# A change to a kernel

A Trainium2 kernel in raw Bass. Each change is traced through the code before it is run; then its result is given, and at the end why.

## The inputs

From the reference program:

~~~python
kernel_name = 'mk_prb_d1_jaxref_r8_040e68'
_drawn_inputs = setup_inputs
def setup_inputs(seed: int=0):
    np.random.seed(seed)
    _w = jnp.asarray
    def _L0_attn_setup():
        import jax, jax.numpy as jnp
        import numpy as np
        from jax import lax
        B, L, H = (2, 128, 256)
        E, N, TR, K = (512, 16, 128, 4)
        key = jax.random.key(seed)
        ks = jax.random.split(key, 10)
        s = lambda d: 1.0 / np.sqrt(d)
        return {'input_states': jax.random.normal(ks[0], (B, L, H), jnp.float32), 'W_in': jax.random.normal(ks[1], (H, 2 * E), jnp.float32) * s(H), 'conv_kernel': jax.random.normal(ks[2], (E, 1, K), jnp.float32) * s(K), 'conv_bias': jax.random.normal(ks[3], (E,), jnp.float32) * 0.01, 'W_x': jax.random.normal(ks[4], (E, TR + 2 * N), jnp.float32) * s(E), 'W_dt': jax.random.normal(ks[5], (TR, E), jnp.float32) * s(TR), 'b_dt': jax.random.normal(ks[6], (E,), jnp.float32) * 0.01, 'W_out': jax.random.normal(ks[7], (E, H), jnp.float32) * s(E), 'A_log': jax.random.uniform(ks[8], (E, N), jnp.float32, 0.0, 2.0), 'D': jax.random.normal(ks[9], (E,), jnp.float32)}
    _L0_attn_in = _L0_attn_setup()
    def _L0_ffn_setup():
        import jax, jax.numpy as jnp
        import numpy as np
        B, S, H, E, K, I = (2, 128, 256, 32, 8, 96)
        key = jax.random.key(seed)
        ks = jax.random.split(key, 5)
        scaled = lambda k, shp, fan: jax.random.normal(k, shp, jnp.float32) * fan ** (-0.5)
        return {'hidden_states': jax.random.normal(ks[0], (B, S, H), jnp.float32), 'router_w': scaled(ks[1], (E, H), H), 'w_gate': scaled(ks[2], (E, H, I), H), 'w_up': scaled(ks[3], (E, H, I), H), 'w_down': scaled(ks[4], (E, I, H), I)}
    _L0_ffn_in = _L0_ffn_setup()
    _d = {'L0_attn_input_states': _L0_attn_in['input_states'], 'L0_attn_W_in': _L0_attn_in['W_in'], 'L0_attn_conv_kernel': _L0_attn_in['conv_kernel'], 'L0_attn_conv_bias': _L0_attn_in['conv_bias'], 'L0_attn_W_x': _L0_attn_in['W_x'], 'L0_attn_W_dt': _L0_attn_in['W_dt'], 'L0_attn_b_dt': _L0_attn_in['b_dt'], 'L0_attn_W_out': _L0_attn_in['W_out'], 'L0_attn_A_log': _L0_attn_in['A_log'], 'L0_attn_D': _L0_attn_in['D'], 'L0_ffn_router_w': _L0_ffn_in['router_w'], 'L0_ffn_w_gate': _L0_ffn_in['w_gate'], 'L0_ffn_w_up': _L0_ffn_in['w_up'], 'L0_ffn_w_down': _L0_ffn_in['w_down']}
    _x0 = _d['L0_attn_input_states']
    _d['L0_attn_input_states'] = jax.random.normal(jax.random.fold_in(jax.random.key(seed), 1), (16, 256, 256), dtype=_x0.dtype)
    del _x0
    return _d
def setup_inputs(seed=0):
    import zlib
    import numpy as np
    out = dict(_drawn_inputs(seed))
    spreads = {}
    factors = {'L0_attn_conv_bias': 8.0, 'L0_attn_b_dt': 22.201}
    for name, (base, spread) in spreads.items():
        noise = np.random.default_rng([zlib.crc32(name.encode()), seed]).standard_normal(out[name].shape)
        drawn = base * np.exp(spread * noise) if base else spread * noise
        out[name] = jnp.asarray(drawn.astype(out[name].dtype))
    for name, factor in factors.items():
        out[name] = (out[name] * factor).astype(out[name].dtype)
    return out
~~~

## The kernel

This version passes the check below. Parts that the changes do not touch are left out, as marked.

~~~python
from contextlib import ExitStack
import concourse.bass as bass
from concourse import mybir
F32 = mybir.dt.float32
F32R = mybir.dt.float32r
ALU = mybir.AluOpType
ACT = mybir.ActivationFunctionType
AX_X = mybir.AxisListType.X
P = 128
def build(nc, x_d, w_in_d, conv_k_d, conv_b_d, w_x_d, w_dt_d, b_dt_d, w_out_d, a_log_d, d_d,
          router_d, w_gate_d, w_up_d, w_down_d, out_d):
    BLOCKS, T, H = x_d.shape
    E, NS = a_log_d.shape
    TAPS = conv_k_d.shape[2]
    R = w_dt_d.shape[0]
    X, _, U = w_gate_d.shape
    TT, HT, ET = T // P, H // P, E // P
    UT = X * U // P
    PAIRS = UT // 2
# ... lines 20 to 30 stand in the diff
    GATE_STEP = (13, 14)
    BY_SCALAR = [name for name in FRONT if name not in ("xnT", "logits")]
    NF, NA = len(FRONT), len(BY_SCALAR)
# ... lines 34 to 39 stand in the diff
        for t in range(2):
            at = (2 * p + t) * P
            for e in range(at // U, (at + P - 1) // U + 1):
                found.append((t, max(e * U - at, 0), min((e + 1) * U - at, P), e))
        return found
    assert all(len(pieces(p)) == 4 for p in range(PAIRS)) and PAIRS % RING == 0
    with ExitStack() as ctx:
        def sb(name, shape, dtype=F32):
            return ctx.enter_context(nc.sbuf_tensor(name, shape, dtype))
        def pb(name, shape):
            return ctx.enter_context(nc.psum_tensor(name, shape, F32))
        def sem(name):
            return ctx.enter_context(nc.semaphore(name))
        w_gate = [sb(f"w_gate_{x}", [P, HT, UT * P], F32R) for x in ("hi", "lo")]
        w_up = [sb(f"w_up_{x}", [P, HT, UT * P], F32R) for x in ("hi", "lo")]
        w_in = [sb(f"w_in_{x}", [P, HT, 2 * E], F32R) for x in ("hi", "lo")]
        router = [sb(f"router_{x}", [P, HT, X], F32R) for x in ("hi", "lo")]
        w_x = sb("w_x", [P, ET, R + 2 * NS])
        w_dt = sb("w_dt", [P, E])
        w_out = sb("w_out", [P, ET, H])
        ident = sb("ident", [P, P])
        neg_a = sb("neg_a", [P, ET, NS])
        conv_k = sb("conv_k", [P, ET, TAPS])
        conv_b = sb("conv_b", [P, ET])
        b_dt = sb("b_dt", [P, ET])
        d_quarter = sb("d_quarter", [P, ET])
        x_in = sb("x_in", [P, TT, H])
        stats = sb("stats", [P, TT, 6])
        moments = sb("moments", [P, TT, 2])
        var_eps = sb("var_eps", [P, TT])
        minus_half = sb("minus_half", [P, TT])
        eps = sb("eps", [P, TT])
        rstd = sb("rstd", [P, TT])
        xnT = [sb(f"xnT_{x}", [P, 2, HT, T], F32R) for x in ("hi", "lo")]
        lmax = sb("lmax", [P, TT])
        logit = sb("logit", [P, TT, X])
        expl = sb("expl", [P, TT, X])
        top = sb("top", [P, TT, TOPK])
        rest = sb("rest", [P, TT, X])
        topsum = sb("topsum", [P, TT])
        inv = sb("inv", [P, TT])
        rw = logit
        low = sb("low", [P, T])
        rwT = low[0:X, :]
        bcT = sb("bcT", [2 * NS, T])
        c_tok = sb("c_tok", [P, 2, TT, 2 * NS])
        PAD = TAPS - 1
        u2p = sb("u2p", [P, 2, ET, PAD + T])
        hp = u2p
        u2 = u2p[:, :, :, PAD:]
        dt = sb("dt", [P, 2, ET, T])
        conv = dt
        du2 = sb("du2", [P, 2, ET, T])
        tmp = du2
        gate2 = sb("gate2", [P, ET, T])
# ... lines 95 to 109 stand in the diff
        b_dram = nc.dram_tensor("b_dram", [2, NS, T], F32).ap()
        w_small_loaded = sem("w_small_loaded")
        w_front_loaded = sem("w_front_loaded")
        w_late_loaded = sem("w_late_loaded")
        staged = [sem(f"staged{k}") for k in range(len(staging))]
# ... lines 115 to 117 left out
        zeroed = sem("zeroed")
# ... lines 119 to 139 left out
        b_stored = sem("b_stored")
# ... lines 141 to 151 left out
        b_loaded = [sem(f"b_loaded{c}") for c in range(2)]
        rw_loaded = [sem(f"rw_loaded{m}") for m in range(RING)]
        w_down_loaded = [sem(f"w_down_loaded{m}") for m in range(RING)]
        decay_ready = sem("decay_ready")
        b_ready = sem("b_ready")
# ... lines 157 to 170 stand in the diff
        stored = sem("stored")
        def wait_alone(eng, signal, value):
            if not isinstance(value, int):
                eng.wait_ge(started, 1)
            eng.wait_ge(signal, value)
        splits = [(w_in[0][:, k, :], w_in[1][:, k, :], w_in_d[k * P:(k + 1) * P, :]) for k in range(HT)]
        es, us = X // WGROUPS, X // WGROUPS * U
        for g in range(WGROUPS):
            for dst, src in ((w_gate, w_gate_d), (w_up, w_up_d)):
# ... lines 180 to 185 left out
        def staged_part(k):
            return staging[k % len(staging)][:, 0:splits[k][0].shape[1]]
# ... lines 188 to 190 left out
            eng.tensor_tensor(lo, staged_part(k), hi.bitcast(F32), ALU.subtract).then_inc(split[k % 2], 1)
        def wait_split(eng, count):
            for by in split:
                eng.wait_ge(by, count // 2)
        def first_pair(i, p=0):
# ... lines 196 to 201 stand in the diff
            body(0, 0, True, False)
            with eng.Fori(0, (BLOCKS - 2) // 2) as g:
                body(2 * g + 1, 1, False, False)
                body(2 * g + 2, 0, False, False)
            body(BLOCKS - 1, 1, False, True)
        block = ctx.enter_context(nc.Block())
        @block.sync
        def _(sp):
            def tokens(dram, i):
                one = dram[i, :, :] if isinstance(i, int) else dram[bass.ds(i, 1), :, :].rearrange("o t h -> (o t) h")
# ... lines 212 to 214 left out
            def load_rw(q, p):
                for t, lo, hi, e in pieces(p):
                    sp.dma_start(rw_rep[lo:hi, p % RING, t, :], rw_dram[q, e:e + 1, :].broadcast_to([hi - lo, T])).then_inc(rw_loaded[p % RING], 16)
            def load_down(p, tiles=(0, 1)):
                for t in tiles:
                    rows = w_down_d.rearrange("e i h -> (e i) h")[(2 * p + t) * P:(2 * p + t + 1) * P, :]
                    sp.dma_start(w_down[:, p % RING, t, :], rows).then_inc(w_down_loaded[p % RING], 16)
            load_x(0)
            sp.dma_start(router_rows, router_d).then_inc(w_small_loaded, 16)
            sp.dma_start(neg_a[:, :, :], a_log_d.rearrange("(c p) n -> p c n", p=P)).then_inc(w_small_loaded, 16)
# ... lines 225 to 227 left out
            for k, (hi, lo, src) in enumerate(splits):
                m = k % len(staging)
                if k >= len(staging):
                    sp.wait_ge(split[k % 2], (k - len(staging)) // 2 + 1)
# ... lines 232 to 241 left out
            for p in range(RING):
# ... lines 243 to 249 left out
            def residual(i, first):
                if not first:
                    wait_alone(sp, stored, i * 16)
                sp.dma_start(res[:, :, :], tokens(x_d, i)).then_inc(res_loaded, 16)
            def main(i, q, first, last, ahead):
                for p in range(PAIRS):
                    if p + 2 < PAIRS or not last:
                        if not (first and p == 0):
                            sp.wait_ge(pair_ready, i * PAIRS + p)
                        load_rw(q if p + 2 < PAIRS else 1 - q, (p + 2) % PAIRS)
# ... lines 260 to 262 left out
                    if p == 3 and not first:
                        store(i - 1)
                    if p == 5:
                        residual(i, first)
                    if (p + 2 < PAIRS or not last) and not (first and p == 0):
                        sp.wait_ge(pair_used, i * PAIRS + p)
                        load_down((p + 2) % PAIRS, (0,))
                        if p == 9 and not last:
                            sp.wait_ge(rw_stored, (i + 2) * 16)
                        load_down((p + 2) % PAIRS, (1,))
            main(0, 0, True, False, True)
            with sp.Fori(0, (BLOCKS - 2) // 2 - 1) as g:
                main(2 * g + 1, 1, False, False, True)
                main(2 * g + 2, 0, False, False, True)
            main(BLOCKS - 3, 1, False, False, True)
            main(BLOCKS - 2, 0, False, False, False)
            main(BLOCKS - 1, 1, False, True, False)
            store(BLOCKS - 1)
            sp.wait_ge(stored, BLOCKS * 16)
            sp.wait_ge(rw_stored, BLOCKS * 16)
            sp.wait_ge(b_stored, BLOCKS * 16)
        @block.gpsimd
        def _(pool):
            pool.memset(minus_half[:, :], -0.5).then_inc(started, 1)
            pool.memset(eps[:, :], 1e-5).then_inc(started, 1)
            pool.memset(ident[:, :], 0.0).then_inc(zeroed, 1)
            pool.memset(hp[:, :, :, 0:PAD], 0.0).then_inc(zeroed, 1)
            pool.wait_ge(zeroed, 1)
            pool.affine_select(out=ident[:, :], in_=ident[:, :], compare_op=ALU.not_equal, fill=1.0, base=0,
                               pattern=[[-1, P]], channel_multiplier=1).then_inc(ident_ready, 1)
            def norm(i):
                pool.wait_ge(started, 2)
                pool.wait_ge(moments_ready, i + 1)
                pool.tensor_tensor(var_eps[:, :], moments[:, :, 1], eps[:, :], ALU.add).then_inc(var_ready, 1)
                pool.wait_ge(var_ready, i + 1)
                pool.tensor_tensor(rstd[:, :], var_eps[:, :], minus_half[:, :], ALU.pow).then_inc(rstd_ready, 1)
# ... lines 299 to 312 stand in the diff
                pool.wait_ge(rw_loaded[p % RING], (i * (PAIRS // RING) + p // RING + 1) * 4 * 16)
                pool.wait_ge(pair_mul, i * PAIRS + p + 1)
                pool.tensor_tensor(moe[:, p % RING, :, :], moe[:, p % RING, :, :], rw_rep[:, p % RING, :, :], ALU.mult).then_inc(pair_ready, 1)
            def tap_1(i, q):
# ... lines 317 to 323 stand in the diff
                split_lo(pool, k)
                if k == 3:
# ... lines 326 to 343 stand in the diff
                        weigh(i, PAIR_AT.index(s - 1))
                    elif s == 0 and not first:
# ... lines 346 to 353 stand in the diff
        @block.scalar
        def _(act):
            act.wait_ge(w_small_loaded, 6 * 16)
            act.activation(neg_a[:, :, :], neg_a[:, :, :], ACT.Exp).then_inc(a_exp, 1)
            act.wait_ge(router_turned, 1)
            act.activation(router[0][:, :, :], front_ps[:, 0, 0:HT * X].rearrange("p (k e) -> p k e", k=HT), ACT.Copy).then_inc(router_hi, 1)
# ... lines 360 to 378 stand in the diff
                    act.activation(xnT[0][:, q, :, :], front_ps[:, :, :], ACT.Copy).then_inc(xnT_hi, 1)
                elif name in ("hid0", "hid1"):
                    e = 2 * (name == "hid1")
                    if first_pair(i) and name == "hid0":
                        act.wait_ge(zeroed, 2)
                    act.activation(hp[:, q, e:e + 2, PAD:], front_ps[:, :, :], ACT.Copy).then_inc(front_read_a, 1)
                elif name == "weightsT":
                    act.activation(rwT, front_ps[0:X, 0, :], ACT.Copy).then_inc(front_read_a, 1)
                    act.wait_ge(front_read_a, read_a(i, name))
                    act.dma_start(rw_dram[q, :, :], rwT).then_inc(rw_stored, 16)
                elif name == "low":
                    act.wait_ge(rw_stored, (i + 1) * 16)
                    act.activation(low[:, :], front_ps[:, 0, :], ACT.Copy, scale=0.5)
                    if not first_pair(i):
                        act.wait_ge(b_stored, i * 16)
                    act.activation(bcT[:, :], front_ps[0:2 * NS, 1, :], ACT.Copy, scale=0.5).then_inc(front_read_a, 1)
                    act.wait_ge(front_read_a, read_a(i, name))
                    act.dma_start(b_dram[q, :, :], bcT[0:NS, :]).then_inc(b_stored, 16)
                elif name == "C":
                    act.activation(c_tok[:, q, :, :], front_ps[:, 0, 0:TT * 2 * NS].rearrange("p (t n) -> p t n", t=TT),
                                   ACT.Copy, scale=0.25).then_inc(front_read_a, 1)
                elif name in ("dt0", "dt1"):
                    e = 2 * (name == "dt1")
                    for j in range(2):
                        last = act.activation(conv[:, q, e + j, :], front_ps[:, j, :], ACT.Identity, bias=b_dt[:, e + j:e + j + 1])
                    last.then_inc(front_read_a, 1)
# ... lines 405 to 411 stand in the diff
                act.activation(expl[:, :, :], logit[:, :, :], ACT.Exp).then_inc(expl_ready, 1)
            def conv_first(i, q):
                act.wait_ge(front_read_a, read_a(i, "hid1"))
                for e in range(ET):
                    act.activation(tmp[:, q, e, :], hp[:, q, e, 1:1 + T], ACT.Copy, scale=conv_k[:, e, 1:2])
                for e in range(ET):
                    last = act.activation(conv[:, q, e, :], hp[:, q, e, 0:T], ACT.Identity, bias=conv_b[:, e:e + 1], scale=conv_k[:, e, 0:1])
                last.then_inc(z_ready, 1)
            def conv_silu(i, q):
                act.wait_ge(conv_step, i * 3 + 3)
                act.activation(tmp[:, q, :, :], conv[:, q, :, :], ACT.Tanh, scale=0.5).then_inc(conv_tanh, 1)
            def minus_abs_exp(i, q):
                act.wait_ge(front_read_a, read_a(i, "dt1"))
                act.activation(tmp[:, q, :, :], conv[:, q, :, :], ACT.Abs).then_inc(soft_step, 1)
                act.wait_ge(soft_step, 3 * i + 1)
                act.activation(tmp[:, q, :, :], tmp[:, q, :, :], ACT.Exp, scale=-1.0).then_inc(soft_step, 1)
            def softplus(i, q):
                act.wait_ge(soft_step, 3 * i + 2)
# ... lines 430 to 440 stand in the diff
                for name in FRONT:
                    if STEP[name] == s:
                        front(name, i, q)
                if s == 3:
# ... lines 445 to 451 left out
            for s in range(NS):
                front_at(s, 0, 0)
                for k in SPLIT_AT[s]:
                    act.wait_ge(staged[k % len(staging)], (k // len(staging) + 1) * 16)
                    act.activation(splits[k][0], staged_part(k), ACT.Copy).then_inc(split_hi, 1)
# ... lines 457 to 487 stand in the diff
            dve.wait_ge(a_exp, 1)
            dve.tensor_scalar(neg_a[:, :, :], neg_a[:, :, :], -1.0, None, ALU.mult).then_inc(a_ready, 1)
            dve.tensor_scalar(d_quarter[:, :], d_quarter[:, :], 0.25, None, ALU.mult).then_inc(a_ready, 1)
            def norm(i):
                dve.wait_ge(x_loaded, (i + 1) * 16)
                for c in range(TT):
# ... lines 494 to 496 left out
                for c in range(TT):
                    last = dve.bn_aggr(moments[:, c, :], stats[:, c, :])
                last.then_inc(moments_ready, 1)
            def normed(i):
                dve.wait_ge(rstd_ready, i + 1)
                for c in range(TT):
                    last = dve.tensor_scalar(x_in[:, c, :], x_in[:, c, :], moments[:, c, 0:1], rstd[:, c:c + 1],
                                             ALU.subtract, ALU.mult)
# ... lines 505 to 508 left out
            def logits(i):
                ps = front_ps[:, 0, 0:TT * X].rearrange("p (t e) -> p t e", t=TT)
                dve.wait_ge(front_filled, filled(i, "logits"))
                dve.tensor_reduce(lmax[:, :], ps, AX_X, ALU.max).then_inc(lmax_ready, 1)
                dve.wait_ge(lmax_ready, 2 * i + 1)
                dve.tensor_tensor(logit[:, :, :], ps, lmax[:, :, None].broadcast_to([P, TT, X]), ALU.subtract).then_inc(lmax_ready, 1)
            def route(i):
                wait_alone(dve, expl_ready, i + 1)
                for c in range(TT):
# ... lines 518 to 520 left out
                for c in range(TT):
                    dve.match_replace(rest[:, c, :], top[:, c, :], expl[:, c, :], -1.0)
                dve.tensor_reduce(topsum[:, :], top[:, :, :], AX_X, ALU.add).then_inc(rw_step, 1)
                dve.wait_ge(rw_step, 3 * i + 1)
                dve.reciprocal(inv[:, :], topsum[:, :]).then_inc(rw_step, 1)
                dve.scalar_tensor_tensor(out=rest[:, :, :], in0=rest[:, :, :], scalar=0.0, in1=expl[:, :, :],
                                         op0=ALU.is_lt, op1=ALU.mult).then_inc(rw_step, 1)
                dve.wait_ge(rw_step, 3 * i + 3)
                if not (isinstance(i, int) and i == 0):
                    dve.wait_ge(front_filled, filled(i - 1, "weightsT"))
                dve.scalar_tensor_tensor(out=rw[:, :, :], in0=rest[:, :, :], scalar=0.5,
                                         in1=inv[:, :, None].broadcast_to([P, TT, X]), op0=ALU.mult, op1=ALU.mult).then_inc(rw_ready, 1)
            def gate(i, half):
                dve.wait_ge(gate_tanh, 2 * i + half + 1)
                g = gate2[:, 2 * half:2 * half + 2, :]
                dve.scalar_tensor_tensor(out=g, in0=g, scalar=1.0, in1=front_ps[:, :, :], op0=ALU.add, op1=ALU.mult).then_inc(gate_read, 1)
            def taps(i, q, k):
                dve.wait_ge(conv_step, 3 * i + k - 1)
                for e in range(ET):
                    last = dve.scalar_tensor_tensor(out=conv[:, q, e, :], in0=hp[:, q, e, k:k + T], scalar=conv_k[:, e, k:k + 1],
                                                    in1=conv[:, q, e, :], op0=ALU.mult, op1=ALU.add)
                last.then_inc(conv_step, 1)
            def silu(i, q):
                dve.wait_ge(conv_tanh, i + 1)
                dve.scalar_tensor_tensor(out=u2[:, q, :, :], in0=tmp[:, q, :, :], scalar=1.0, in1=conv[:, q, :, :],
                                         op0=ALU.add, op1=ALU.mult).then_inc(u2_ready, 1)
            def steps(i, q):
# ... lines 548 to 580 stand in the diff
                dve.tensor_tensor(res[:, :, :], res[:, :, :], out_ps[:, :, :], ALU.add).then_inc(res_ready, 1)
            def front_at(s, i, q):
                if s == 0:
                    normed(i)
                if s == 1:
                    turned_lo(i, q)
                if s == 5:
                    logits(i)
                if s == 7:
                    route(i)
                if s in TAP_STEP:
                    taps(i, q, 2 + TAP_STEP.index(s))
# ... lines 593 to 598 left out
                front_at(s, 0, 0)
                for k in SPLIT_AT[s][0::2]:
                    split_lo(dve, k)
            def main(i, q, first, last):
# ... lines 603 to 632 stand in the diff
            pe.wait_ge(ident_ready, 1)
            pe.wait_ge(w_small_loaded, 6 * 16)
            for k in range(HT):
                last = pe.transpose(front_ps[:, 0, k * X:(k + 1) * X], router_rows[:, k * P:(k + 1) * P], ident[0:X, 0:X])
            last.then_inc(router_turned, 1)
            def split_product(out, w, x, start=True, stop=True):
                terms = [(k, a, b) for k in range(HT) for a, b in ((0, 0), (0, 1), (1, 0))]
                for at, (k, a, b) in enumerate(terms):
                    last = pe.matmul(out, w(a, k), x(b, k), start=(at == 0), stop=(at == len(terms) - 1))
                return last
            def front(name, i, q):
                if name == "xnT":
                    if first_pair(i):
                        pe.wait_ge(router_ready, 1)
                    elif not (isinstance(i, int) and i == 1):
                        pe.wait_ge(gate_read, 2 * (i - 1))
                    pe.wait_ge(xn_ready, i + 1)
                    for h in range(HT):
                        for c in range(TT):
                            last = pe.transpose(front_ps[:, h, c * P:(c + 1) * P], x_in[:, c, h * P:(h + 1) * P], ident[:, :])
                elif name == "logits":
                    pe.wait_ge(front_read_a, read_a(i, "hid1"))
                    for c in range(TT):
                        last = split_product(front_ps[:, 0, c * X:(c + 1) * X], lambda a, k: xnT[a][:, q, k, c * P:(c + 1) * P],
                                             lambda b, k: router[b][:, k, :])
                elif name in ("hid0", "hid1"):
                    if name == "hid0":
                        pe.wait_ge(front_read_v, i + 1)
                        if first_pair(i):
# ... lines 662 to 664 left out
                    for j in range(2):
                        m = 2 * (name == "hid1") + j
                        last = split_product(front_ps[:, j, :], lambda a, k: w_in[a][:, k, m * P:(m + 1) * P],
                                             lambda b, k: xnT[b][:, q, k, :])
                elif name == "weightsT":
                    pe.wait_ge(rw_ready, i + 1)
                    for c in range(TT):
                        last = pe.transpose(front_ps[0:X, 0, c * P:(c + 1) * P], rw[:, c, :], ident[:, :])
                elif name == "low":
                    pe.wait_ge(front_read_a, read_a(i, "weightsT"))
                    if first_pair(i):
                        pe.wait_ge(w_front_loaded, 2 * 16)
                    pe.wait_ge(u2_ready, i + 1)
                    for e in range(ET):
                        last = pe.matmul(front_ps[:, 0, :], w_x[:, e, 0:R], u2[:, q, e, :], start=(e == 0), stop=(e == ET - 1))
                    for e in range(ET):
                        last = pe.matmul(front_ps[0:2 * NS, 1, :], w_x[:, e, R:R + 2 * NS], u2[:, q, e, :],
                                         start=(e == 0), stop=(e == ET - 1))
                elif name == "C":
                    pe.wait_ge(front_read_a, read_a(i, "dt1"))
                    for c in range(TT):
                        last = pe.matmul(front_ps[:, 0, c * 2 * NS:(c + 1) * 2 * NS], bcT[:, c * P:(c + 1) * P],
                                         ident[0:2 * NS, 0:2 * NS], start=True, stop=True)
                elif name in ("dt0", "dt1"):
# ... lines 689 to 693 left out
            def gate(i, q, half, last):
                if half == 0:
                    if not last:
                        pe.wait_ge(front_read_a, read_a(i + 1, "C"))
                    else:
                        pe.wait_ge(gate_read, 2 * i)
                else:
                    pe.wait_ge(gate_read, 2 * i + 1)
                for j in range(2):
                    m = ET + 2 * half + j
# ... lines 704 to 725 stand in the diff
                    group = (2 * p + 1) * WGROUPS // UT
# ... lines 727 to 738 stand in the diff
                if p == 0 and not first_pair(i):
                    pe.wait_ge(res_ready, i)
                for j in range(2):
                    for c in range(TT):
                        last = pe.matmul(out_ps[:, c, :], moe[:, p % RING, j, c * P:(c + 1) * P], w_down[:, p % RING, j, :],
                                         start=(p == 0 and j == 0 and c == 0), stop=False, skip_group_check=True)
                last.then_inc(pair_used, 1)
# ... lines 746 to 768 stand in the diff
                            pair_in(i, q, p, which)
                        if which == 1 and p >= 2:
# ... lines 771 to 780 stand in the diff
                        if not last and STEP[name] == s:
                            front(name, i + 1, 1 - q)
                    if s in GATE_STEP:
# ... lines 784 to 793 stand in the diff
        'L0_ffn_w_gate', 'L0_ffn_w_up', 'L0_ffn_w_down']
def kernel(**inputs):
    import numpy as _np
    import concourse.bacc as _bacc
# ... lines 798 to 810 left out
~~~

## The check

Each version is built for the chip and then run in the instruction-level simulator with its race detector on. The run must end, and the outputs must be finite and agree with the reference within bounds. A version can fail by a data race, a semaphore race, a deadlock, NaN or inf, wrong values, a read of memory that it has not written, or a refusal by the build. The simulator fills memory that was never written with NaN and refuses most reads of bytes that still belong to an earlier tile. The race detector takes semaphore waits and drains, with what follows from them, as order. Queue order serves between TensorE's matmuls and transposes, except in the row-tile case below; on another engine it does not order a compute instruction's write after an earlier compute instruction's read, whatever the distance. It also counts as data races, when nothing orders them, two engines on one PSUM bank and 32-partition quadrant, reads included; two matmuls from different row tiles of one tiling mode into one bank and quadrant; and two Pool instructions in which different Q7 cores both read or both write the same 16 partitions, the cores being counted from each operand's start partition. A wait on an engine's compute instruction covers its earlier compute instructions. Most reads of SBUF or PSUM bytes last written under another tensor's name are refused, padding included.

## Change 1, to the kernel above

~~~diff
--- before.py
+++ after.py
@@ -20,11 +20,15 @@
     TOPK = 8
     assert (TT, HT, ET, R, NS) == (2, 2, 4, P, 16) and BLOCKS % 2 == 0 and UT == 24
     HALVES = [2, 2, 1, 0, 2, 2, 2, 2, 2, 1, 1, 1, 2, 1, 1, 2]
-    AHEAD = 2
+    AHEAD = 1
     assert HALVES[0] == 2 and len(HALVES) == NS and sum(HALVES) == 2 * PAIRS
     def halves(s):
         return range(sum(HALVES[:s]), sum(HALVES[:s + 1]))
     PAIR_AT = [s for p in range(PAIRS) for s in range(NS) if 2 * p + 1 in halves(s)]
+    def early(s):
+        return halves(s)[:1]
+    def late(s):
+        return halves(s)[1:]
     FRONT = ["xnT", "hid0", "hid1", "logits", "weightsT", "low", "dt0", "dt1", "C"]
     STEP = {"xnT": 1, "hid0": 2, "hid1": 3, "logits": 4, "weightsT": 8, "low": 9, "dt0": 10, "dt1": 11, "C": 12}
     TAP_STEP = (5, 6)
@@ -34,6 +38,8 @@
     BCH = 2
     CHUNKS = NS // BCH
     RING = 3
+    STATES = 4
+    BANKS = 3
     WGROUPS = 4
     def pieces(p):
         found = []
@@ -95,15 +101,15 @@
         b_rep = sb("b_rep", [P, 2, BCH, T])
         rw_rep = sb("rw_rep", [P, RING, 2, T])
         w_down = sb("w_down", [P, RING, 2, H])
-        decay = sb("decay", [P, 2, ET, T])
-        state = sb("state", [P, 2, ET, T])
+        state = sb("state", [P, STATES, ET, T])
         acc = sb("acc", [P, TT, E])
         moe = sb("moe", [P, RING, 2, T])
         res = sb("res", [P, TT, H])
-        staging = [x[:, m, :, :].rearrange("p e t -> p (e t)") for x in (decay, state) for m in range(2)]
+        staging = [state[:, m, :, :].rearrange("p e t -> p (e t)") for m in range(STATES)]
         router_rows = acc[0:X, 0, 0:H]
-        pair_ps = pb("pair_ps", [P, 2, 2, 2, T])
-        turn_ps = pb("turn_ps", [P, TT, E])
+        pair_ps = pb("pair_ps", [P, BANKS, 2, T])
+        decay = pb("decay", [P, 2, 2, T])
+        turn_ps = pb("turn_ps", [P, E])
         out_ps = pb("out_ps", [P, TT, H])
         front_ps = pb("front_ps", [P, 2, T])
         rw_dram = nc.dram_tensor("rw_dram", [2, X, T], F32).ap()
@@ -157,14 +163,17 @@
         scanned = sem("scanned")
         turned = sem("turned")
         added = sem("added")
-        pair_filled = sem("pair_filled")
+        gate_in = sem("gate_in")
+        up_in = sem("up_in")
         pair_tanh = sem("pair_tanh")
         pair_mul = sem("pair_mul")
         pair_ready = sem("pair_ready")
         pair_used = sem("pair_used")
         y_turned = sem("y_turned")
-        y_step = sem("y_step")
+        gate_done = sem("gate_done")
+        y_summed = sem("y_summed")
         y_ready = sem("y_ready")
+        decay_zeroed = sem("decay_zeroed")
         out_filled = sem("out_filled")
         res_loaded = sem("res_loaded")
         res_ready = sem("res_ready")
@@ -196,6 +205,10 @@
             return isinstance(i, int) and i == 0 and p == 0
         def filled(i, name):
             return i * NF + FRONT.index(name) + 1
+        def bank(p, which):
+            return pair_ps[:, (2 * p + which) % BANKS, :, :]
+        def half_at(i, n, h):
+            return (i * NS + n) * 2 + h + 1
         def read_a(i, name):
             return i * NA + BY_SCALAR.index(name) + 1
         def blocks(eng, body):
@@ -299,14 +312,15 @@
             def step_input(i, q):
                 pool.wait_ge(dt_ready, i + 1)
                 pool.tensor_tensor(du2[:, q, :, :], u2[:, q, :, :], dt[:, q, :, :], ALU.mult).then_inc(du_ready, 1)
-            def state_input(i, q, n, m):
+            def state_input(i, q, n):
+                m = n % STATES
                 if n == 0:
                     pool.wait_ge(du_ready, i + 1)
                 if n % BCH == 0:
                     c = n // BCH
                     pool.wait_ge(b_loaded[c % 2], (i * (CHUNKS // 2) + c // 2 + 1) * 16)
-                if not (isinstance(i, int) and i == 0 and n < 2):
-                    pool.wait_ge(turned, i * NS + n - 1)
+                if not (isinstance(i, int) and i == 0 and n < STATES):
+                    pool.wait_ge(turned, half_at(i, n - STATES, 1))
                 pool.tensor_tensor(state[:, m, :, :], du2[:, q, :, :],
                                    b_rep[:, n // BCH % 2, n % BCH, :][:, None, :].broadcast_to([P, ET, T]), ALU.mult).then_inc(b_ready, 1)
             def weigh(i, p):
@@ -317,7 +331,7 @@
                 pool.wait_ge(z_ready, i + 1)
                 pool.tensor_tensor(conv[:, q, :, :], conv[:, q, :, :], tmp[:, q, :, :], ALU.add).then_inc(conv_step, 1)
             def gated(i, q):
-                pool.wait_ge(y_ready, 2 * i + 1)
+                pool.wait_ge(y_summed, 2 * i + 2)
                 pool.tensor_tensor(u2[:, q, :, :], u2[:, q, :, :], gate2[:, :, :], ALU.mult).then_inc(y_ready, 1)
             norm(0)
             for k in range(1, len(splits), 2):
@@ -326,18 +340,20 @@
                     tap_1(0, 0)
             step_input(0, 0)
             wait_split(pool, len(splits))
-            pool.memset(decay[:, :, :, 0:1], 0.0).then_inc(zeroed, 1)
-            state_input(0, 0, 0, 0)
+            state_input(0, 0, 0)
+            state_input(0, 0, 1)
             def main(i, q, first, last):
                 for s in range(NS):
                     if s == 1:
                         weigh(i, 0)
                         if not first:
                             gated(i - 1, 1 - q)
-                    if s < NS - 1:
-                        state_input(i, q, s + 1, (s + 1) % 2)
+                    if not last and s == 14:
+                        step_input(i + 1, 1 - q)
+                    if s < NS - 2:
+                        state_input(i, q, s + 2)
                     elif not last:
-                        state_input(i + 1, 1 - q, 0, 0)
+                        state_input(i + 1, 1 - q, s + 2 - NS)
                     if not last and s == 0:
                         norm(i + 1)
                     if s > 1 and s - 1 in PAIR_AT:
@@ -346,8 +362,6 @@
                         weigh(i - 1, PAIRS - 1)
                     if not last and s == 4:
                         tap_1(i + 1, 1 - q)
-                    if not last and s == 14:
-                        step_input(i + 1, 1 - q)
             blocks(pool, main)
             weigh(BLOCKS - 1, PAIRS - 1)
             gated(BLOCKS - 1, 1)
@@ -360,19 +374,23 @@
             def load_b(q, c):
                 src = b_dram[q, c * BCH:(c + 1) * BCH, :]
                 act.dma_start(b_rep[:, c % 2, :, :], src[None, :, :].broadcast_to([P, BCH, T])).then_inc(b_loaded[c % 2], 16)
-            def decays(i, q, n, m):
-                if n == 0:
+            def decays(i, q, n, h):
+                if n == 0 and h == 0:
                     act.wait_ge(dt_ready, i + 1)
-                if not (isinstance(i, int) and i == 0 and n < 2):
-                    act.wait_ge(scanned, i * NS + n - 1)
-                for e in range(ET):
-                    last = act.activation(decay[:, m, e, 1:T], dt[:, q, e, 1:T], ACT.Exp, scale=neg_a[:, e, n:n + 1])
+                if not (isinstance(i, int) and i == 0 and n == 0):
+                    act.wait_ge(scanned, half_at(i, n - 1, h))
+                for j in range(2):
+                    e = 2 * h + j
+                    last = act.activation(decay[:, h, j, 1:T], dt[:, q, e, 1:T], ACT.Exp, scale=neg_a[:, e, n:n + 1])
                 last.then_inc(decay_ready, 1)
+            def tanh(i, units):
+                for p in (b // 2 for b in units if b % 2 == 0):
+                    pair(i, p)
             def pair(i, p):
-                act.wait_ge(pair_filled, i * PAIRS + p + 1)
+                act.wait_ge(gate_in, i * PAIRS + p + 1)
                 if not (isinstance(i, int) and i == 0 and p < RING):
                     act.wait_ge(pair_used, i * PAIRS + p - RING + 1)
-                act.activation(moe[:, p % RING, :, :], pair_ps[:, p % 2, 0, :, :], ACT.Tanh, scale=0.5).then_inc(pair_tanh, 1)
+                act.activation(moe[:, p % RING, :, :], bank(p, 0), ACT.Tanh, scale=0.5).then_inc(pair_tanh, 1)
             def front(name, i, q):
                 act.wait_ge(front_filled, filled(i, name))
                 if name == "xnT":
@@ -405,7 +423,7 @@
             def gate(i, half):
                 act.wait_ge(gate_filled, 2 * i + half + 1)
                 if half == 0 and not first_pair(i):
-                    act.wait_ge(y_ready, 2 * i)
+                    act.wait_ge(y_ready, i)
                 act.activation(gate2[:, 2 * half:2 * half + 2, :], front_ps[:, :, :], ACT.Tanh, scale=0.5).then_inc(gate_tanh, 1)
             def router_exp(i):
                 act.wait_ge(lmax_ready, i * 2 + 2)
@@ -430,11 +448,10 @@
                 act.activation(tmp[:, q, :, :], tmp[:, q, :, :], ACT.Ln, bias=1.0).then_inc(soft_step, 1)
             def first_state(i, q):
                 if not (isinstance(i, int) and i == 0):
-                    act.wait_ge(y_turned, i)
+                    act.wait_ge(y_turned, 2 * i)
                 for c in range(TT):
-                    act.wait_ge(turned, i * NS + 1)
-                    last = act.activation(acc[:, c, :], turn_ps[:, c, :], ACT.Copy, scale=c_tok[:, q, c, NS:NS + 1])
-                last.then_inc(added, 1)
+                    act.wait_ge(turned, half_at(i, 0, c))
+                    act.activation(acc[:, c, :], turn_ps[:, :], ACT.Copy, scale=c_tok[:, q, c, NS:NS + 1]).then_inc(added, 1)
             def front_at(s, i, q):
                 if s == 12:
                     softplus(i, q)
@@ -457,31 +474,38 @@
             act.wait_ge(b_stored, 16)
             for c in range(2):
                 load_b(0, c)
-            act.wait_ge(zeroed, 3)
-            decays(0, 0, 0, 0)
+            for h in range(2):
+                decays(0, 0, 0, h)
             def main(i, q, first, last):
                 for s in range(NS):
-                    if s < NS - 1:
-                        decays(i, q, s + 1, (s + 1) % 2)
-                    elif not last:
-                        decays(i + 1, 1 - q, 0, 0)
-                    if s in PAIR_AT:
-                        pair(i, PAIR_AT.index(s))
+                    c = s // BCH
+                    if s % BCH == 0 and (c + 2 < CHUNKS or not last):
+                        if c + 2 == CHUNKS:
+                            wait_alone(act, b_stored, (i + 2) * 16)
+                        act.wait_ge(b_ready, i * NS + (c + 1) * BCH)
+                        load_b(q if c + 2 < CHUNKS else 1 - q, (c + 2) % CHUNKS)
+                    for h in range(2):
+                        if h == 1:
+                            tanh(i, early(s))
+                        elif s > 0:
+                            tanh(i, late(s - 1))
+                        elif not first:
+                            tanh(i - 1, late(NS - 1))
+                        if s < NS - 1:
+                            decays(i, q, s + 1, h)
+                        elif not last:
+                            decays(i + 1, 1 - q, 0, h)
                     if s == 1:
                         first_state(i, q)
                     if not last:
                         front_at(s, i + 1, 1 - q)
                     if s in GATE_STEP:
                         gate(i, GATE_STEP.index(s))
-                    c = (s - 1) // BCH
-                    if s % BCH == 1 and (c + 2 < CHUNKS or not last):
-                        if c + 2 == CHUNKS:
-                            wait_alone(act, b_stored, (i + 2) * 16)
-                        act.wait_ge(b_ready, i * NS + (c + 1) * BCH)
-                        load_b(q if c + 2 < CHUNKS else 1 - q, (c + 2) % CHUNKS)
             blocks(act, main)
+            tanh(BLOCKS - 1, late(NS - 1))
         @block.vector
         def _(dve):
+            dve.memset(decay[:, :, :, 0:1], 0.0).then_inc(decay_zeroed, 1)
             dve.wait_ge(router_hi, 1)
             dve.tensor_tensor(router[1][:, :, :], front_ps[:, 0, 0:HT * X].rearrange("p (k e) -> p k e", k=HT),
                               router[0][:, :, :].bitcast(F32), ALU.subtract).then_inc(router_ready, 1)
@@ -548,33 +572,39 @@
                 dve.wait_ge(soft_step, 3 * i + 3)
                 dve.scalar_tensor_tensor(out=dt[:, q, :, :], in0=conv[:, q, :, :], scalar=0.0, in1=tmp[:, q, :, :],
                                          op0=ALU.max, op1=ALU.add).then_inc(dt_ready, 1)
-            def scan(i, n, m):
-                dve.wait_ge(decay_ready, i * NS + n + 1)
-                dve.wait_ge(b_ready, i * NS + n + 1)
-                h = state[:, m, :, :].rearrange("p e t -> p (e t)")
-                dve.tensor_tensor_scan(h, decay[:, m, :, :].rearrange("p e t -> p (e t)"), h, 0.0,
+            def scan(i, n, h):
+                if first_pair(i) and n == 0 and h == 0:
+                    dve.wait_ge(decay_zeroed, 1)
+                dve.wait_ge(decay_ready, half_at(i, n, h))
+                if h == 0:
+                    dve.wait_ge(b_ready, i * NS + n + 1)
+                x = state[:, n % STATES, 2 * h:2 * h + 2, :].rearrange("p e t -> p (e t)")
+                dve.tensor_tensor_scan(x, decay[:, h, :, :].rearrange("p e t -> p (e t)"), x, 0.0,
                                        ALU.mult, ALU.add).then_inc(scanned, 1)
-            def add_state(i, q, n):
-                for c in range(TT):
-                    dve.wait_ge(turned, i * NS + n + 1)
-                    scale = c_tok[:, q, c, NS + n:NS + n + 1]
-                    dve.wait_ge(added, i * NS + n)
-                    last = dve.scalar_tensor_tensor(out=acc[:, c, :], in0=turn_ps[:, c, :], scalar=scale,
-                                                    in1=acc[:, c, :], op0=ALU.mult, op1=ALU.add)
-                last.then_inc(added, 1)
-            def pair(i, p):
-                dve.wait_ge(pair_tanh, i * PAIRS + p + 1)
-                m = moe[:, p % RING, :, :]
-                dve.scalar_tensor_tensor(out=m, in0=m, scalar=1.0, in1=pair_ps[:, p % 2, 0, :, :],
-                                         op0=ALU.add, op1=ALU.mult).then_inc(y_step, 1)
-                dve.wait_ge(y_step, i * PAIRS + p + 1)
-                dve.tensor_tensor(m, m, pair_ps[:, p % 2, 1, :, :], ALU.mult).then_inc(pair_mul, 1)
-            def gated_sum(i, q):
-                dve.wait_ge(y_turned, i + 1)
-                for e in range(ET):
+            def add_state(i, q, n, c):
+                dve.wait_ge(turned, half_at(i, n, c))
+                scale = c_tok[:, q, c, NS + n:NS + n + 1]
+                dve.wait_ge(added, half_at(i, n - 1, c))
+                dve.scalar_tensor_tensor(out=acc[:, c, :], in0=turn_ps[:, :], scalar=scale,
+                                         in1=acc[:, c, :], op0=ALU.mult, op1=ALU.add).then_inc(added, 1)
+            def pair(i, units):
+                for p, which in (divmod(b, 2) for b in units):
+                    m = moe[:, p % RING, :, :]
+                    if which == 0:
+                        dve.wait_ge(pair_tanh, i * PAIRS + p + 1)
+                        dve.scalar_tensor_tensor(out=m, in0=m, scalar=1.0, in1=bank(p, 0),
+                                                 op0=ALU.add, op1=ALU.mult).then_inc(gate_done, 1)
+                    else:
+                        dve.wait_ge(up_in, i * PAIRS + p + 1)
+                        dve.wait_ge(gate_done, i * PAIRS + p + 1)
+                        dve.tensor_tensor(m, m, bank(p, 1), ALU.mult).then_inc(pair_mul, 1)
+            def gated_sum(i, q, h):
+                dve.wait_ge(y_turned, 2 * i + h + 1)
+                for j in range(2):
+                    e = 2 * h + j
                     last = dve.scalar_tensor_tensor(out=u2[:, q, e, :], in0=u2[:, q, e, :], scalar=d_quarter[:, e:e + 1],
-                                                    in1=turn_ps[:, e // 2, (e % 2) * T:(e % 2 + 1) * T], op0=ALU.mult, op1=ALU.add)
-                last.then_inc(y_ready, 1)
+                                                    in1=turn_ps[:, j * T:(j + 1) * T], op0=ALU.mult, op1=ALU.add)
+                last.then_inc(y_summed, 1)
             def total(i):
                 dve.wait_ge(out_filled, i + 1)
                 dve.wait_ge(res_loaded, (i + 1) * 16)
@@ -603,30 +633,33 @@
                 for s in range(NS):
                     if s - 1 in GATE_STEP:
                         gate(i, GATE_STEP.index(s - 1))
-                    if s == 1:
-                        pair(i, 0)
-                        if not first:
-                            gated_sum(i - 1, 1 - q)
-                    scan(i, s, s % 2)
+                    for h in range(2):
+                        scan(i, s, h)
+                        if s > 1:
+                            add_state(i, q, s - 1, h)
+                        elif s == 0 and not first:
+                            add_state(i - 1, 1 - q, NS - 1, h)
+                        elif s == 1 and not first:
+                            gated_sum(i - 1, 1 - q, h)
+                        if h == 1:
+                            pair(i, early(s))
+                        elif s > 0:
+                            pair(i, late(s - 1))
+                        elif not first:
+                            pair(i - 1, late(NS - 1))
                     if s == 0 and not last:
                         norm(i + 1)
-                    if s > 1:
-                        add_state(i, q, s - 1)
-                    elif s == 0 and not first:
-                        add_state(i - 1, 1 - q, NS - 1)
-                    if s > 1 and s - 1 in PAIR_AT:
-                        pair(i, PAIR_AT.index(s - 1))
-                    elif s == 0 and not first:
-                        pair(i - 1, PAIRS - 1)
                     if not last:
                         front_at(s, i + 1, 1 - q)
                     if s == 2 and not first:
                         total(i - 1)
             blocks(dve, main)
             end = BLOCKS - 1
-            pair(end, PAIRS - 1)
-            add_state(end, 1, NS - 1)
-            gated_sum(end, 1)
+            pair(end, late(NS - 1))
+            for c in range(TT):
+                add_state(end, 1, NS - 1, c)
+            for h in range(2):
+                gated_sum(end, 1, h)
             total(end)
         @block.tensor
         def _(pe):
@@ -704,22 +737,25 @@
                     done = split_product(front_ps[:, j, :], lambda a, k: w_in[a][:, k, m * P:(m + 1) * P],
                                          lambda b, k: xnT[b][:, q, k, :])
                 done.then_inc(gate_filled, 1)
-            def turn(i, n, m):
-                pe.wait_ge(scanned, i * NS + n + 1)
-                if n > 0:
-                    pe.wait_ge(added, i * NS + n)
-                elif not (isinstance(i, int) and i == 0):
-                    pe.wait_ge(y_ready, 2 * i - 1)
-                for c in range(TT):
-                    for e in range(ET):
-                        last = pe.transpose(turn_ps[:, c, e * P:(e + 1) * P], state[:, m, e, c * P:(c + 1) * P], ident[:, :])
+            def turn(i, n, c):
+                if c == 0:
+                    pe.wait_ge(scanned, half_at(i, n, 1))
+                if c == 1 or n > 0:
+                    pe.wait_ge(added, half_at(i, n, c) - 1)
+                elif not first_pair(i):
+                    pe.wait_ge(y_summed, 2 * i)
+                for e in range(ET):
+                    last = pe.transpose(turn_ps[:, e * P:(e + 1) * P], state[:, n % STATES, e, c * P:(c + 1) * P], ident[:, :])
                 last.then_inc(turned, 1)
-            def turn_y(i):
-                pe.wait_ge(added, (i + 1) * NS)
-                for e in range(ET):
+            def turn_y(i, h):
+                if h == 0:
+                    pe.wait_ge(added, half_at(i, NS - 1, 1))
+                else:
+                    pe.wait_ge(y_summed, 2 * i + 1)
+                for j in range(2):
                     for c in range(TT):
-                        at = (e % 2) * T + c * P
-                        last = pe.transpose(turn_ps[:, e // 2, at:at + P], acc[:, c, e * P:(e + 1) * P], ident[:, :])
+                        at, e = j * T + c * P, 2 * h + j
+                        last = pe.transpose(turn_ps[:, at:at + P], acc[:, c, e * P:(e + 1) * P], ident[:, :])
                 last.then_inc(y_turned, 1)
             def pair_in(i, q, p, which):
                 if isinstance(i, int) and i == 0:
@@ -727,12 +763,13 @@
                     wait_split(pe, HT + (group + 1) * 2 * HT)
                 if which == 0 and not (isinstance(i, int) and i == 0 and p < 2):
                     pe.wait_ge(pair_mul, i * PAIRS + p - 1)
+                if which == 1 and not first_pair(i, p):
+                    pe.wait_ge(gate_done, i * PAIRS + p)
                 for j in range(2):
                     t = 2 * p + j
-                    last = split_product(pair_ps[:, p % 2, which, j, :], lambda a, k: (w_gate, w_up)[which][a][:, k, t * P:(t + 1) * P],
+                    last = split_product(bank(p, which)[:, j, :], lambda a, k: (w_gate, w_up)[which][a][:, k, t * P:(t + 1) * P],
                                          lambda b, k: xnT[b][:, q, k, :])
-                if which == 1:
-                    last.then_inc(pair_filled, 1)
+                last.then_inc(up_in if which else gate_in, 1)
             def pair_out(i, p):
                 pe.wait_ge(w_down_loaded[p % RING], (i * (PAIRS // RING) + p // RING + 1) * 2 * 16)
                 pe.wait_ge(pair_ready, i * PAIRS + p + 1)
@@ -746,23 +783,32 @@
             def project_y(i, q):
                 if isinstance(i, int) and i == 0:
                     pe.wait_ge(w_late_loaded, 16)
-                pe.wait_ge(y_ready, 2 * i + 2)
+                pe.wait_ge(y_ready, i + 1)
                 for e in range(ET):
                     for c in range(TT):
                         last = pe.matmul(out_ps[:, c, :], u2[:, q, e, c * P:(c + 1) * P], w_out[:, e, :],
                                          start=False, stop=(e == ET - 1), skip_group_check=True)
                 last.then_inc(out_filled, 1)
+            def second(i, s, first):
+                if s == 0 and not first:
+                    turn(i - 1, NS - 1, 1)
+                elif s == 1 and not first:
+                    turn_y(i - 1, 1)
+                elif s > 1:
+                    turn(i, s - 1, 1)
             for name in FRONT:
                 front(name, 0, 0)
-                if name in ("logits", "C"):
+                if name == "C":
                     for which in range(2):
-                        pair_in(0, 0, int(name == "C"), which)
+                        pair_in(0, 0, 0, which)
             def main(i, q, first, last):
                 for s in range(NS):
                     if s == 0 and not first:
-                        turn(i - 1, NS - 1, 1)
-                    if s > 2:
-                        turn(i, s - 1, (s - 1) % 2)
+                        turn(i - 1, NS - 1, 0)
+                    if s == 1 and not first:
+                        turn_y(i - 1, 0)
+                    if s > 1:
+                        turn(i, s - 1, 0)
                     for h in halves(s):
                         p, which = h // 2, h % 2
                         if not (first and p < AHEAD):
@@ -771,10 +817,13 @@
                             pair_out(i, p - 2)
                         elif which == 1 and not first:
                             pair_out(i - 1, PAIRS - 2 + p)
-                        if s == 1 and h == min(halves(1)) and not first:
-                            turn_y(i - 1)
-                    if s in (1, 2):
-                        turn(i, s - 1, (s - 1) % 2)
+                        if h == min(halves(s)):
+                            second(i, s, first)
+                    if not halves(s):
+                        second(i, s, first)
+                    if s == 1:
+                        for c in range(TT):
+                            turn(i, 0, c)
                     if s == 2 and not first:
                         project_y(i - 1, 1 - q)
                     for name in FRONT:
@@ -784,10 +833,12 @@
                         gate(i, q, GATE_STEP.index(s), last)
             blocks(pe, main)
             end = BLOCKS - 1
-            turn(end, NS - 1, 1)
+            for c in range(TT):
+                turn(end, NS - 1, c)
             pair_out(end, PAIRS - 2)
             pair_out(end, PAIRS - 1)
-            turn_y(end)
+            for h in range(2):
+                turn_y(end, h)
             project_y(end, 1)
 _INS = ['L0_attn_input_states', 'L0_attn_W_in', 'L0_attn_conv_kernel', 'L0_attn_conv_bias', 'L0_attn_W_x',
         'L0_attn_W_dt', 'L0_attn_b_dt', 'L0_attn_W_out', 'L0_attn_A_log', 'L0_attn_D', 'L0_ffn_router_w',
~~~

### Trace

1. The hunks in order.
   - `AHEAD` goes from 2 to 1. `early`/`late`, `STATES = 4` and `BANKS = 3` are added.
   - Buffers: SBUF `decay` is dropped, `state` gets 4 slots, `staging` lies on `state`. In PSUM, `pair_ps` has 3 banks, `decay` 2, `turn_ps` 1.
   - Semaphores: `gate_in`, `up_in`, `gate_done`, `y_summed` and `decay_zeroed` come in. `pair_filled` and `y_step` go.
   - Helpers `bank` and `half_at` are added.
   - Pool: `state_input` uses slot n%4, runs two steps ahead, and `step_input` moves before it. `gated` waits on `y_summed`.
   - Scalar: decays by halves, tanh by units, `load_b` on even steps, `first_state` by token half.
   - Vector: memset of `decay`, and scan, `add_state`, pair and `gated_sum` by halves.
   - Tensor: `turn` and `turn_y` by halves, new bank waits, new order.

2. Space. PSUM: `pair_ps` 3·2·256·4 = 6 KiB, `decay` 4 KiB, `turn_ps` 2, `out_ps` 2, `front_ps` 2. The sum is 16 KiB, eight banks exactly, each first index of `pair_ps` and `decay` on a bank boundary. SBUF drops by 8 KiB: the old decay (8) and state (8) become state (16), and with sizes 2·4·256·4 = 8 KiB each the total is in fact level. No growth.

3. Operands. `decay` is fp32 in PSUM, written by ScalarE and VectorE. The Trainium skill's PSUM page allows 4-byte writes from both, and at most one PSUM tensor input to a VectorE instruction. The scan takes `decay` from PSUM and `x` from SBUF; multiply by `bank(p, 1)` takes one too. Each scan covers 2·256 = 512 words, one bank.

4. Who writes `decay` before the first read? Column 0 comes from the VectorE memset, and the first scan waits `decay_zeroed` 1. Columns 1..255 come from `decays`. Does the memset race ScalarE in the bank? `decays(0,0,0,0)` waits `dt_ready` 1, which VectorE raises after the memset, so the wait covers it. Columns 1..T never touch column 0 again.

5. Reuse of decay bank h. `act.wait_ge(scanned, half_at(i, n - 1, h))`: for i=0, n=1, h=0 the value is 1, scan (0,0). For n=1, h=1 it is 2. For i=1, n=0, h=1: (16-1)·2+2 = 32, scan (0,15,1). ScalarE therefore writes bank h only after its scan, while VectorE may read the other bank. The scan waits `decay_ready` half_at(i,n,h), raised in the same order.

6. State slots. Pool writes n%4 after `turned` half_at(i, n-4, 1). n=4, i=0: value 2, both token halves of state 0. i=1, n=0: (16-4)·2+2 = 26, turn (0,12,1). Both scans precede those turns, since `turn` waits `scanned` half_at(i,n,1). The h=1 scan has no `b_ready` wait, but h=0 on the same engine waited for the whole slot.
   Staging shares these slots: `wait_split(pool, len(splits))` stands before `state_input(0, 0, 0)`. The removed memset took `zeroed` to 3; its printed waiter is removed too, and `zeroed` 2 remains reachable.

7. Pair banks. Unit b = 2p+which uses b%3, and 24%3 = 0 keeps it across blocks. Unit 3 (p=1, up) overwrites unit 0: waits `gate_done` 1. Unit 4 overwrites unit 1: `pair_mul` i·12+1. Unit 24 (i=1, p=0): `pair_mul` 11, pair 10's up is unit 21. Unit 25 overwrites 22: `gate_done` 12. `gate_done` follows `pair_tanh`, so ScalarE's read is covered. With `AHEAD = 1`, units 0 and 1 are preissued after `"C"` and skipped once in main.

8. `turn_ps`, now one bank. turn(i,n,0) with n>0 waits `added` 2(16i+n); turn(i,n,1) waits one more, the add of half 0. turn(i,0,0) waits `y_summed` 2i; turn_y(0) waits all 32(i+1) adds; turn_y(1) waits `y_summed` 2i+1. Every reader ends before the next transpose. `gated_sum` reads `j*T`, where `turn_y` put `j * T + c * P` with e = 2h+j: layouts agree.

9. Is `added`, raised by two engines, a semaphore race? ScalarE raises 32i+1 and 32i+2 after `y_turned` 2i, itself after add 32i. VectorE's first add of the block waits turn(i,1,0), which waits 32i+2. The increments are ordered. The acc read-after-write has `added` half_at(i, n-1, c), exactly the last write of that token half.

10. `y_ready` is now raised by Pool alone. ScalarE's gate waits i, meaning `gated(i-1)` read `gate2`. `project_y` waits i+1. `gated` waits 2i+2, both sums. u2 of that parity is next written by `hid0`, whose product follows `project_y` on TensorE.

11. `b_rep`. At s=0 ScalarE waits `b_ready` 16i+2, so states 0 and 1 have consumed chunk 0, then loads chunk 2. At s=12 chunk 0 of the next block waits `b_stored` (i+2)·16; that store is issued at step 9. Pool's chunk waits keep one load in flight per semaphore.

12. Deadlock, block start. TensorE s=0: turn(15,0), unit 0 (`pair_mul` 12i-1, unit 21, VectorE step 14), turn(15,1) needing the half-0 add of VectorE s=0, unit 1 needing unit 22 (step 15), pair_out(10) needing Pool's weigh at 15.
    s=1: turn_y(0), unit 2, turn_y(1) after gated_sum 0, unit 3, pair_out(11) with weigh at Pool s=0, then turn(0,0) after both sums. Sum 1 follows scan (1,1), whose decay is from ScalarE step 0. Then `first_state`, then turn(0,1). ScalarE's decays(2,h) before it need only scans of state 1. Pool s=1 waits unit 1 and both sums, then makes state 3; ScalarE s=2 waits on that. No cycle.

13. Middle and end. s=4: unit 5 waits gates 0,1; pair_out(0) pair 0; turn(3,1) the half-0 add; unit 6 waits pairs 0,1. VectorE handles 5 at s=4, 6 at s=5, after ScalarE's tanh at s=5 with `pair_used` 12i+1, pair_out(0). s=5: unit 7 needs gate 2, unit 8 pair 2, all earlier. s=14: Pool's `step_input` waits `dt_ready` i+2; the line issuing it on VectorE is left out, yet state 15 was made at s=13, so scans through 15 need nothing later from Pool. End: unit 23 is odd, so tanh has nothing; TensorE's turns, pair_out(10), pair_out(11), turn_y and sums meet their VectorE counterparts in order.

14. Aliases. `step_input` now precedes state 0 of the next block, which waits `du_ready`. It writes du2 of the other parity after `dt_ready`, past the last tmp read. dt of one parity is rewritten by the convolution after ScalarE has waited on `scanned` of its last decay, so that write follows those reads.

15. Weighing. No fault was found in races, slots, counts or layout. The riskiest new access is ScalarE's write of a PSUM decay bank beside VectorE's scan, closed by `act.wait_ge(scanned, half_at(i, n - 1, h))`. Residual risk lies in left-out lines and the long wait chain. The forecast is a pass.

Verdict before the run: it passes the check (chance of passing: 87 in 100).

### Result

The version passed the check. It also gave the right result on a Trainium2 chip.

## Why change 1 passed

A near version deadlocked:

~~~text
DeadlockException: Deadlock detected!
simulate(): machine quiescent with 40 timeline(s) still parked — deadlock:
  core 0 I-1855: parked on SemWait { wait: SyncWait { sync_type: semaphore, id: 155, ant_name: Some("scanned"), wait_mode: sem_ge_reg, wait_value: None, wait_reg: Some("Activation_tmp_1852") }, receive_overhead_ns: 8 }
  core 0 I-200: parked on SemWait { wait: SyncWait { sync_type: semaphore, id: 162, ant_name: Some("pair_ready"), wait_mode: sem_ge_imm, wait_value: Some(11), wait_reg: None }, receive_overhead_ns: 0 }
[cut]
~~~

From that version to this one:

~~~diff
--- before.py
+++ after.py
@@ -349,4 +349,6 @@
                         if not first:
                             gated(i - 1, 1 - q)
+                    if not last and s == 14:
+                        step_input(i + 1, 1 - q)
                     if s < NS - 2:
                         state_input(i, q, s + 2)
@@ -361,6 +363,4 @@
                     if not last and s == 4:
                         tap_1(i + 1, 1 - q)
-                    if not last and s == 14:
-                        step_input(i + 1, 1 - q)
             blocks(pool, main)
             weigh(BLOCKS - 1, PAIRS - 1)
@@ -479,4 +479,10 @@
             def main(i, q, first, last):
                 for s in range(NS):
+                    c = s // BCH
+                    if s % BCH == 0 and (c + 2 < CHUNKS or not last):
+                        if c + 2 == CHUNKS:
+                            wait_alone(act, b_stored, (i + 2) * 16)
+                        act.wait_ge(b_ready, i * NS + (c + 1) * BCH)
+                        load_b(q if c + 2 < CHUNKS else 1 - q, (c + 2) % CHUNKS)
                     for h in range(2):
                         if h == 1:
@@ -496,10 +502,4 @@
                     if s in GATE_STEP:
                         gate(i, GATE_STEP.index(s))
-                    c = (s - 1) // BCH
-                    if s % BCH == 1 and (c + 2 < CHUNKS or not last):
-                        if c + 2 == CHUNKS:
-                            wait_alone(act, b_stored, (i + 2) * 16)
-                        act.wait_ge(b_ready, i * NS + (c + 1) * BCH)
-                        load_b(q if c + 2 < CHUNKS else 1 - q, (c + 2) % CHUNKS)
             blocks(act, main)
             tanh(BLOCKS - 1, late(NS - 1))
~~~

The easiest place to break is Pool's two-state lead. At `s == 14`, `state_input(i + 1, 1 - q, s + 2 - NS)` means n = 0, whose first wait is `pool.wait_ge(du_ready, i + 1)`; with block i+1 passed in, that value is i+2. Only `step_input(i + 1, 1 - q)`, on Pool itself, raises `du_ready` to it. The passing version puts that call before `state_input`.

The near version put it after, so Pool waited for its own later instruction. The message fits block 0. `pair_ready` 11 comes from `weigh(0, 10)`. Unit 21 lies in step 14, so that weigh runs at Pool's `s == 15`, never reached. ScalarE's register wait on `scanned` is likely `decays` for state 1 of block 1. The value there would be 33, and that scan waits for `b_ready` 17, the state Pool never made. The printed lines of the message name neither `du_ready` nor Pool.

`step_input` itself waits for `dt_ready` i+2. State 15 was already made at `s == 13`, so VectorE's scans can go on to that point.

The deciding rule comes from the code: an engine cannot meet a wait by an instruction that it issues later. The simulator and the chip both ran the passing order; the near version on a chip is not run.

The trace in hindsight. The forecast was right. Step 14 decided it, "`step_input` now precedes state 0 of the next block, which waits `du_ready`", with step 13 giving "state 15 was made at s=13". Neither says that the reverse order hangs.

Step 2 is false in "SBUF drops by 8 KiB": 8 + 8 KiB become 16 KiB, a change of 0, as its own later words say.

Step 12 is incomplete: before `decays` for half 1 at s=1, ScalarE also runs tanh for pair 1, waiting for `gate_in` 12i+2 and `pair_used` 12i-1; both are reachable.

Step 13 rested on a left-out VectorE line for `dt_ready`. The pass settles that doubt and the long wait chain for the simulator; the chip gave the right result too.

To carry over. When a producer loop is moved further ahead, list the waits that now fall in an earlier step, and check that any increment made by the same engine stands before its wait in that engine's order.
